# A change to a kernel

A Trainium2 kernel in Tile for eight cores. Each change is traced through the code before it is run; then its result is given, and at the end why.

## The inputs

From the reference program:

~~~python
kernel_name = 'mk_hybrid_d1_jaxref_r8_1b6fe1'
~~~

The reference program's inputs, by name, type and shape, before any split over the cores:

~~~text
L0_attn_a_hidden_states: bfloat16 [8, 256, 256]
L0_attn_a_q_a_w: bfloat16 [192, 256]
L0_attn_a_q_a_ln_w: bfloat16 [192]
L0_attn_a_q_a_ln_b: bfloat16 [192]
L0_attn_a_q_b_w: bfloat16 [2048, 192]
L0_attn_a_q_rope_w: bfloat16 [1024, 192]
L0_attn_a_kv_a_w: bfloat16 [128, 256]
L0_attn_a_kv_a_ln_w: bfloat16 [64]
L0_attn_a_kv_a_ln_b: bfloat16 [64]
L0_attn_a_kv_b_w: bfloat16 [4096, 64]
L0_attn_a_o_w: bfloat16 [256, 2048]
L0_attn_b_W_in: bfloat16 [1024, 256]
L0_attn_b_conv_w: bfloat16 [512, 512]
L0_attn_b_W_x: bfloat16 [160, 512]
L0_attn_b_W_dt: bfloat16 [512, 128]
L0_attn_b_b_dt: bfloat16 [512]
L0_attn_b_D: bfloat16 [512]
L0_attn_b_W_out: bfloat16 [256, 512]
L0_ffn_gate_cp: bfloat16 [2033]
L0_ffn_up_cp: bfloat16 [2033]
L0_ffn_down_cp: bfloat16 [2033]
~~~

## The kernel

This version passes the check below.

~~~python
import math
import ml_dtypes
import numpy as np
import concourse.bass as bass
from concourse import mybir
from concourse.masks import make_identity
F32 = mybir.dt.float32
BF = mybir.dt.bfloat16
AF = mybir.ActivationFunctionType
ALU = mybir.AluOpType
NCORES = 8
NT = 8
N_CP = 2033
N_SAMPLES = 262144
EPS = 1e-5
SCALE = 1.0 / math.sqrt(192.0)
ALLAX = ("core_a", "core_b", "hbm")
def input_shard_spec():
    return {
        "L0_attn_a_hidden_states": (ALLAX, None, None),
        "L0_attn_a_q_b_w": (ALLAX, None),
        "L0_attn_a_q_rope_w": (ALLAX, None),
        "L0_attn_a_kv_b_w": (ALLAX, None),
        "L0_attn_a_o_w": (None, ALLAX),
        "L0_attn_b_W_in": (None, "hbm"),
        "L0_attn_b_conv_w": (("core_a", "core_b"), None),
        "L0_attn_b_D": (("core_a", "core_b"),),
        "L0_attn_b_W_out": (ALLAX, None),
    }
def _spline_table():
    t = np.linspace(0.0, N_CP - 1.0, N_SAMPLES, dtype=np.float64)
    i = np.clip(np.floor(t).astype(np.int64), 0, N_CP - 2)
    f = (t - i).astype(np.float32).astype(np.float64)
    f2, f3 = f * f, f * f * f
    w = [0.5 * (-f + 2 * f2 - f3), 0.5 * (2 - 5 * f2 + 3 * f3), 0.5 * (f + 4 * f2 - 3 * f3), 0.5 * (-f2 + f3)]
    n = np.arange(N_SAMPLES)
    row, col = n // 256, n % 256
    core, p = row // 128, row % 128
    beta = np.zeros((NCORES, 128, NT, 256), np.float64)
    for k in range(4):
        idx = np.clip(i + k - 1, 0, N_CP - 1)
        tap = idx - (254 * core + 2 * p - 3)
        assert tap.min() >= 0 and tap.max() < NT
        np.add.at(beta, (core, p, tap, col), w[k])
    return beta.reshape(NCORES * 128, NT * 256).astype(ml_dtypes.bfloat16)
def _rope_tables():
    inv = 1.0 / 10000.0 ** (np.arange(0, 64, 2, dtype=np.float32) / 64)
    fr = np.outer(np.arange(256, dtype=np.float32), inv)
    emb = np.concatenate([fr, fr], -1)
    cos, sin = np.cos(emb), np.sin(emb)
    sgn = np.concatenate([-np.ones(32), np.ones(32)])
    ssin = sin * sgn
    cq = np.concatenate([cos.T, cos.T], 0)
    sq = np.concatenate([ssin.T, ssin.T], 0)
    ck = np.concatenate([cos[:128], cos[128:]], 1)
    sk = np.concatenate([ssin[:128], ssin[128:]], 1)
    bf = ml_dtypes.bfloat16
    return np.concatenate([cq, sq], 1).astype(bf), np.concatenate([ck, sk], 1).astype(bf)
def _run(streams):
    live = list(streams)
    while live:
        live.sort(key=lambda st: st[0])
        dt = next(live[0][1], None)
        if dt is None:
            live.pop(0)
        else:
            live[0][0] += dt
def kernel(tc, ins, outs):
    nc = tc.nc
    I = {k.replace("L0_", ""): v for k, v in ins.items()}
    out = outs[0]
    V, S, G, T = nc.vector, nc.scalar, nc.gpsimd, nc.tensor
    ENG = mybir.EngineType
    beta_d = nc.inline_tensor(_spline_table(), name="beta_tab")
    rq_np, rk_np = _rope_tables()
    ropeq_d = nc.inline_tensor(rq_np, name="ropeq_tab")
    ropek_d = nc.inline_tensor(rk_np, name="ropek_tab")
    zero_d = nc.inline_tensor(np.zeros((4, 15), ml_dtypes.bfloat16), name="zero_tab")
    cpd = nc.dram_tensor("cp_pad", [3 * 2048 + 15], BF)
    with tc.sbuf_pool(name="wp", bufs=1) as W, tc.sbuf_pool(name="wk", bufs=2) as K, \
            tc.psum_pool(name="ps", bufs=1) as PS, tc.manual_schedule():
        def st(shape, dt, name):
            return W.tile(shape, dt, name=name)
        def bank(i, dt=F32):
            return PS.tile([128, 512] if dt == F32 else [128, 1024], dt, name="b%d" % i, tag="b%d" % i, bufs=1)
        rs_ = st([96, 2, 256], BF, "rs")
        ra = st([96, 8, 512], BF, "ra")
        qs = st([96, 2, 128], BF, "qs")
        qa = st([96, 8, 256], BF, "qa")
        vs = st([128, 256], BF, "vs")
        va = st([128, 8, 256], BF, "va")
        fs = st([128, 768], BF, "fs")
        fa = st([128, 8, 768], BF, "fa")
        bs = st([128, 384], BF, "bs")
        ba = st([128, 8, 384], BF, "ba")
        os_ = st([128, 2, 256], BF, "os")
        oa = [st([128, 8, 256], BF, "oa%d" % b) for b in range(2)]
        x = st([128, 2, 256], BF, "x")
        qbw = st([128, 2, 192], BF, "qbw")
        kvbw = st([128, 4, 64], BF, "kvbw")
        qrw = st([128, 192], BF, "qrw")
        qaw = st([96, 2, 256], BF, "qaw")
        kvaw = st([128, 256], BF, "kvaw")
        ropek = st([128, 256], BF, "ropek")
        ow = st([128, 2, 256], BF, "ow")
        qlw = st([96, 2], BF, "qlw")
        qlb = st([96, 2], BF, "qlb")
        klw = st([128, 1], BF, "klw")
        klb = st([128, 1], BF, "klb")
        cw = st([128, 3, NT], BF, "cw")
        beta = st([128, NT, 256], BF, "beta")
        wix = st([128, 4, 128], BF, "wix")
        wiz = st([128, 128], BF, "wiz")
        cvw = st([128, 512], BF, "cvw")
        wo = st([32, 512], BF, "wo")
        dvec = st([128, 1], BF, "dvec")
        ropeq = st([128, 512], BF, "ropeq")
        nc.sync.dma_start(out=x[:], in_=I["attn_a_hidden_states"][0].rearrange("(b p) h -> p b h", p=128))
        nc.sync.dma_start(out=qrw[:], in_=I["attn_a_q_rope_w"][:, :])
        nc.sync.dma_start(out=qbw[:], in_=I["attn_a_q_b_w"].rearrange("(h d) l -> d h l", d=128))
        nc.sync.dma_start(out=kvbw[:], in_=I["attn_a_kv_b_w"].rearrange("(h d) l -> d h l", d=128))
        nc.sync.dma_start(out=qaw[:], in_=I["attn_a_q_a_w"].rearrange("(c p) h -> p c h", p=96))
        nc.sync.dma_start(out=kvaw[:], in_=I["attn_a_kv_a_w"][:, :])
        nc.sync.dma_start(out=ow[:], in_=I["attn_a_o_w"].rearrange("(c p) d -> p c d", p=128))
        nc.sync.dma_start(out=ropek[:], in_=ropek_d[:, :])
        pid = nc.sync.partition_id()
        with nc.allow_non_contiguous_dma(reason="per-partition norm vectors"):
            nc.sync.dma_start(out=qlw[:], in_=I["attn_a_q_a_ln_w"].rearrange("(c p) -> p c", p=96))
            nc.sync.dma_start(out=qlb[:], in_=I["attn_a_q_a_ln_b"].rearrange("(c p) -> p c", p=96))
        ident = st([128, 128], BF, "ident")
        make_identity(nc, ident[:])
        for m, nm in enumerate(("ffn_gate_cp", "ffn_up_cp", "ffn_down_cp")):
            G.dma_start(out=cpd[15 + 2048 * m:15 + 2048 * m + N_CP].rearrange("(o n) -> o n", o=1), in_=I[nm].rearrange("(o n) -> o n", o=1))
        G.dma_start(out=bass.AP(cpd, 0, [[2048, 4], [1, 15]]), in_=zero_d[:, :])
        nc.sync.dma_start(out=cw[:], in_=bass.AP(cpd, pid * 254 + 12, [[2, 128], [2048, 3], [1, NT]]))
        nc.sync.dma_start(out=ropeq[:], in_=ropeq_d[:, :])
        nc.sync.dma_start(out=beta[:], in_=beta_d[bass.ds(pid * 128, 128), :].rearrange("p (j h) -> p j h", j=NT))
        nc.sync.dma_start(out=cvw[:], in_=I["attn_b_conv_w"][:, :])
        nc.sync.dma_start(out=wiz[:], in_=I["attn_b_W_in"][bass.ds((pid // 2) * 128 + 512, 128), :])
        nc.sync.dma_start(out=wix[:], in_=I["attn_b_W_in"][0:512, :].rearrange("(c p) h -> p c h", p=128))
        mhalf = st([128, 1], F32, "mhalf")
        V.memset(mhalf[:], -0.5)
        epst = st([128, 1], F32, "epst")
        V.memset(epst[:], EPS)
        ones = st([128, 1], F32, "ones")
        V.memset(ones[:], 1.0)
        kle = st([128, 4], F32, "kle")
        V.memset(kle[:, 0:1], 1.0)
        V.memset(kle[:, 1:2], 0.0)
        V.memset(kle[:, 2:3], 1.0)
        V.memset(kle[:, 3:4], 0.0)
        qlf = st([96, 4], F32, "qlf")
        warm = st([128, 1], F32, "warm")
        S.activation(warm[:], ones[:], AF.Sqrt, bias=epst[:])
        perm = st([128, 256], BF, "perm")
        for h in range(2):
            V.tensor_copy(perm[:, h * 64:h * 64 + 64], ident[:, (1 - h) * 64:(1 - h) * 64 + 64])
            for u in range(2):
                d0, s0 = 128 + h * 64 + u * 32, (1 - h) * 64 + (1 - u) * 32
                V.tensor_copy(perm[:, d0:d0 + 32], ident[:, s0:s0 + 32])
        def rstd_pow(mv):
            ve = K.tile([128, 1], F32, name="ve")
            V.tensor_scalar(ve[:], mv[:, 1:2], EPS, None, op0=ALU.add)
            rs = K.tile([128, 1], F32, name="rs")
            G.tensor_tensor(rs[:], ve[:], mhalf[:], op=ALU.pow)
            return rs
        def rstd_sqrt(mv, n):
            sd = K.tile([128, n], F32, name="sd%d" % n)
            S.activation(sd[:], mv[:, :, 1], AF.Sqrt, bias=epst[:])
            rs = K.tile([128, n], F32, name="rq%d" % n)
            V.reciprocal(rs[:], sd[:])
            return rs
        def stats(src, dst):
            s6 = K.tile([128, 6], F32, name="s6")
            V.bn_stats(s6[:], src)
            V.bn_aggr(dst, s6[:])
        with tc.collective(replica_groups=[list(range(NCORES))],
                           shared_outs=[qa[:], va[:], fa[:], ba[:], oa[0][:], oa[1][:], ra[:]], sems=7) as cc:
            def bcast(i, dst, src):
                inc = cc.remote_dma_broadcast_einops(dst, src, remote_sem=cc.sems[i], repeat="R p f -> S p R f")
                cc.wait_inc(cc.sems[i], inc, acquire=[dst])
            def busy(n):
                pz = bank(7)
                for _ in range(n):
                    T.matmul(pz[:], lhsT=ident[:], rhs=x[:].rearrange("p b h -> p (b h)"), start=True, stop=True)
            pr = bank(4, BF)
            for c in range(2):
                for k in range(2):
                    T.transpose(pr[0:96, c * 256 + k * 128:c * 256 + k * 128 + 128], qrw[:, c * 96:c * 96 + 96], perm[:, k * 128:k * 128 + 128])
            S.activation(rs_[:].rearrange("p c f -> p (c f)"), pr[0:96, 0:512], AF.Copy)
            bcast(6, ra[:], rs_[:].rearrange("p c f -> p (c f)"))
            mvx = st([128, 2, 2], F32, "mvx")
            rx = st([128, 2], F32, "rx")
            sx = st([128, 2], F32, "sx")
            for b in range(2):
                stats(x[:, b, :], mvx[:, b, :])
                S.activation(sx[:, b:b + 1], mvx[:, b, 1:2], AF.Sqrt, bias=epst[:])
            pa = bank(3)
            for c in range(2):
                for h in range(2):
                    T.matmul(pa[0:96, c * 128 + h * 64:c * 128 + h * 64 + 64], lhsT=qbw[:, h, c * 96:c * 96 + 96],
                             rhs=kvbw[:, 2 * h, :], start=True, stop=True)
            S.activation(qs[:].rearrange("p c f -> p (c f)"), pa[0:96, 0:256], AF.Copy)
            bcast(0, qa[:], qs[:].rearrange("p c f -> p (c f)"))
            G.dma_start(out=klw[0:64, :], in_=I["attn_a_kv_a_ln_w"].rearrange("(p o) -> p o", o=1))
            G.dma_start(out=klb[0:64, :], in_=I["attn_a_kv_a_ln_b"].rearrange("(p o) -> p o", o=1))
            G.dma_start(out=dvec[:], in_=I["attn_b_D"].rearrange("(p o) -> p o", o=1))
            G.dma_start(out=wo[:], in_=I["attn_b_W_out"][:, :])
            xn = st([128, 2, 256], BF, "xn")
            for b in range(2):
                V.reciprocal(rx[:, b:b + 1], sx[:, b:b + 1])
                V.tensor_scalar(xn[:, b, :], x[:, b, :], mvx[:, b, 0:1], rx[:, b:b + 1], op0=ALU.subtract, op1=ALU.mult)
            pw = bank(0, BF)
            wat = st([128, 2, 320], BF, "wat")
            for hb in range(2):
                for c in range(2):
                    T.transpose(pw[:, hb * 320 + c * 96:hb * 320 + c * 96 + 96], qaw[:, c, hb * 128:hb * 128 + 128], ident[0:96, 0:96])
                T.transpose(pw[:, hb * 320 + 192:hb * 320 + 320], kvaw[:, hb * 128:hb * 128 + 128], ident[:])
            S.activation(wat[:].rearrange("p a b -> p (a b)"), pw[:, 0:640], AF.Copy)
            xt = st([128, 2, 256], BF, "xt")
            for b in range(2):
                px = bank(5 + b, BF)
                for hb in range(2):
                    T.transpose(px[:, hb * 128:hb * 128 + 128], xn[:, b, hb * 128:hb * 128 + 128], ident[:])
                V.tensor_copy(xt[:, :, b * 128:b * 128 + 128], px[:, 0:256].rearrange("p (a s) -> p a s", a=2))
            qn = st([128, 2, 192], BF, "qn")
            kc = st([128, 2, 193], BF, "kc")
            V.memset(kc[:, :, 192:193], 1.0)
            V.tensor_copy(qlf[:, 0:2], qlw[:])
            V.tensor_copy(qlf[:, 2:4], qlb[:])
            mvq = st([128, 2, 2], F32, "mvq")
            mvk = st([128, 2, 2], F32, "mvk")
            plk = bank(2)
            plq = bank(1)
            plq1 = bank(4)
            for b in range(2):
                for hb in range(2):
                    T.matmul((plq, plq1)[b][:, 0:192], lhsT=xt[:, hb, b * 128:b * 128 + 128], rhs=wat[:, hb, 0:192], start=(hb == 0), stop=(hb == 1))
            for b in range(2):
                for hb in range(2):
                    T.matmul(plk[:, b * 128:b * 128 + 128], lhsT=xt[:, hb, b * 128:b * 128 + 128], rhs=wat[:, hb, 192:320], start=(hb == 0), stop=(hb == 1))
            pr2 = bank(3, BF)
            for h in range(2):
                for c in range(2):
                    T.transpose(pr2[:, h * 256 + c * 128:h * 256 + c * 128 + 128], ow[:, c, h * 128:h * 128 + 128], ident[:])
            busy(5)
            for b in range(2):
                stats((plq, plq1)[b][:, 0:192], mvq[:, b, :])
            sq = K.tile([128, 2], F32, name="sdq")
            S.activation(sq[:], mvq[:, :, 1], AF.Sqrt, bias=epst[:])
            for b in range(2):
                stats(plk[:, b * 128:b * 128 + 64], mvk[:, b, :])
            sk_ = K.tile([128, 2], F32, name="sdk")
            S.activation(sk_[:], mvk[:, :, 1], AF.Sqrt, bias=epst[:])
            rq = K.tile([128, 2], F32, name="rqq")
            V.reciprocal(rq[:], sq[:])
            nmq = K.tile([128, 1], F32, name="nmq")
            V.scalar_tensor_tensor(out=nmq[:], in0=mvq[:, 1, 0:1], scalar=-1.0, in1=rq[:, 1:2], op0=ALU.mult, op1=ALU.mult)
            S.activation(qn[:, 1, :], plq1[:, 0:192], AF.Identity, scale=rq[:, 1:2], bias=nmq[:])
            V.tensor_scalar(qn[:, 0, :], plq[:, 0:192], mvq[:, 0, 0:1], rq[:, 0:1], op0=ALU.subtract, op1=ALU.mult)
            pq = [bank(6, BF), bank(0, BF)]
            for b in (1, 0):
                for c in range(2):
                    T.transpose(pq[c][0:96, b * 128:b * 128 + 128], qn[:, b, c * 96:c * 96 + 96], ident[:])
            rk = K.tile([128, 2], F32, name="rqk")
            V.reciprocal(rk[:], sk_[:])
            nmk = K.tile([128, 2], F32, name="nmk")
            V.scalar_tensor_tensor(out=nmk[:], in0=mvk[:, :, 0], scalar=-1.0, in1=rk[:], op0=ALU.mult, op1=ALU.mult)
            for b in range(2):
                S.activation(kc[:, b, 128:192], plk[:, b * 128:b * 128 + 64], AF.Identity, scale=rk[:, b:b + 1], bias=nmk[:, b:b + 1])
            owt = st([128, 2, 256], BF, "owt")
            qt = st([96, 2, 256], BF, "qt")
            V.tensor_scalar(qt[:, 0, :], pq[0][0:96, 0:256], qlf[:, 0:1], qlf[:, 2:3], op0=ALU.mult, op1=ALU.add)
            S.activation(qt[:, 1, :], pq[1][0:96, 0:256], AF.Identity, scale=qlf[:, 1:2], bias=qlf[:, 3:4])
            S.activation(kc[:, :, 0:64], kc[:, :, 128:192], AF.Copy)
            busy(2)
            ck = ropek[:, 0:128].rearrange("p (b d) -> p b d", b=2)
            sk = ropek[:, 128:256].rearrange("p (b d) -> p b d", b=2)
            pkv = plk[:, 0:256].rearrange("p (b d) -> p b d", b=2)
            k1 = K.tile([128, 2, 64], BF, name="k1")
            k2 = K.tile([128, 2, 64], BF, name="k2")
            V.tensor_tensor(k1[:], pkv[:, :, 64:128], ck, op=ALU.mult)
            V.tensor_tensor(k2[:, :, 0:32], pkv[:, :, 96:128], sk[:, :, 0:32], op=ALU.mult)
            V.tensor_tensor(k2[:, :, 32:64], pkv[:, :, 64:96], sk[:, :, 32:64], op=ALU.mult)
            V.tensor_tensor(kc[:, :, 64:128], k1[:], k2[:], op=ALU.add)
            for e in range(2):
                h = slice(64 * e, 64 * e + 64)
                for i, v in enumerate((klw, klb)):
                    V.tensor_copy(kle[h, 2 * e + i:2 * e + i + 1], v[0:64, :])
            for v in (klw, klb):
                V.tensor_copy(v[64:128, :], v[0:64, :])
            dg = st([128, NT, 3, 128], BF, "dg")
            cwb = st([128, NT * 3], BF, "cwb")
            G.tensor_copy(cwb[:].rearrange("p (j m) -> p j m", m=3), cw[:].rearrange("p m j -> p j m"))
            G.affine_select(out=dg[:].rearrange("p j m r -> p (j m) r"),
                            in_=cwb[:].unsqueeze(2).to_broadcast([128, NT * 3, 128]),
                            compare_op=ALU.is_equal, fill=0.0, base=0, pattern=[[0, NT * 3], [-1, 128]], channel_multiplier=1)
            kt = st([128, 2, 256], BF, "kt")
            def keys_t():
                pk = [bank(6, BF), bank(5, BF)]
                for e in range(2):
                    for b in range(2):
                        T.transpose(pk[e][:, b * 128:b * 128 + 128], kc[:, b, e * 64:e * 64 + 128], ident[:])
                V.tensor_scalar(kt[:, 0, :], pk[0][:, 0:256], kle[:, 0:1], kle[:, 1:2], op0=ALU.mult, op1=ALU.add)
                S.activation(kt[:, 1, :], pk[1][:, 0:256], AF.Identity, scale=kle[:, 2:3], bias=kle[:, 3:4])
            def prep_v():
                S.activation(owt[:].rearrange("p a b -> p (a b)"), pr2[:, 0:512], AF.Copy)
                pv = bank(5)
                for h in range(2):
                    T.matmul(pv[h * 64:h * 64 + 64, 0:256], lhsT=kvbw[:, 2 * h + 1, :], rhs=owt[:, h, :], start=True, stop=True)
                S.activation(vs[:], pv[:, 0:256], AF.Copy)
                bcast(1, va[:], vs[:])
            def prep_b():
                cvd = st([128, 512], BF, "cvd")
                V.tensor_scalar(cvd[:], cvw[:], dvec[:, 0:1], None, op0=ALU.mult)
                pc = bank(0, BF)
                for k in range(4):
                    T.transpose(pc[:, k * 128:k * 128 + 128], cvd[:, k * 128:k * 128 + 128], ident[:])
                T.transpose(pc[:, 512:640], wiz[:], ident[:])
                for k in range(4):
                    T.transpose(pc[:, 640 + k * 32:640 + k * 32 + 32], wo[:, k * 128:k * 128 + 128], ident[0:32, 0:32])
                cvt = st([128, 4, 128], BF, "cvt")
                V.tensor_copy(cvt[:].rearrange("p a b -> p (a b)"), pc[:, 0:512])
                V.tensor_copy(bs[:, 128:384], pc[:, 512:768])
                yield
                pm = bank(2)
                for k in range(4):
                    T.matmul(pm[:, 0:128], lhsT=wix[:, k, :], rhs=cvt[:, k, :], start=(k == 0), stop=(k == 3))
                V.tensor_copy(bs[:, 0:128], pm[:, 0:128])
                bcast(3, ba[:], bs[:])
                yield
            def prep_f():
                for hb in range(2):
                    pf = bank(7)
                    for j in range(NT):
                        T.matmul(pf[:, 0:384], lhsT=beta[:, j, hb * 128:hb * 128 + 128], rhs=dg[:, j, :, :].rearrange("p m r -> p (m r)"),
                                 start=(j == 0), stop=(j == NT - 1))
                        if j == 3:
                            yield
                    S.activation(fs[:, hb * 384:hb * 384 + 256], pf[:, 0:256], AF.Copy)
                    S.activation(fs[:, hb * 384 + 256:hb * 384 + 384].rearrange("p (q d) -> p q d", q=4),
                                 pf[:, 256:384].rearrange("p (d q) -> p q d", q=4), AF.Copy)
                    if hb == 1:
                        bcast(2, fa[:], fs[:])
                    yield
            qav = qa[:].rearrange("p r (c f) -> p r c f", c=2)
            rav = ra[:].rearrange("p r (c f) -> p r c f", c=2)
            qe = st([128, 8, 256], BF, "qe")
            qo = st([128, 8, 256], BF, "qo")
            ctxT = st([128, 8, 256], BF, "ctxT")
            rcs = st([128, 32], F32, "rcs")
            x1 = st([128, 2, 256], F32, "x1")
            x2 = st([128, 2, 256], F32, "x2")
            x3 = st([128, 2, 256], F32, "x3")
            cosb = ropeq[:, 0:256].unsqueeze(1).to_broadcast([128, 2, 256])
            sinb = ropeq[:, 256:512].unsqueeze(1).to_broadcast([128, 2, 256])
            v2 = lambda t: t.rearrange("p (u s) -> p u s", u=2)
            def q_mm(d, k):
                p_ = bank(k)
                for u in range(2):
                    for c in range(2):
                        T.matmul(p_[:, u * 256:u * 256 + 256], lhsT=(qav[:, 2 * d + u, c, :], rav[:, 2 * d + u, c, 0:128], rav[:, 2 * d + u, c, 128:256])[k], rhs=qt[:, c, :],
                                 start=(c == 0), stop=(c == 1))
                return p_
            def q_abs(d):
                p_ = q_mm(d, 0)
                g2 = slice(2 * d, 2 * d + 2)
                S.activation(qe[0:64, g2, :], v2(p_[0:64, :]), AF.Copy)
                S.activation(qo[64:128, g2, :], v2(p_[64:128, :]), AF.Copy)
            def q_rope(d, eng, between=None):
                g2 = slice(2 * d, 2 * d + 2)
                ts = []
                for k, tab in ((1, cosb), (2, sinb)):
                    p_ = q_mm(d, k)
                    t_ = K.tile([128, 2, 256], BF, name="t%d" % k)
                    V.tensor_tensor(t_[:], v2(p_[:]), tab, op=ALU.mult)
                    ts.append(t_)
                    if between is not None:
                        between[k - 1]()
                eng.tensor_tensor(qo[0:64, g2, :], ts[0][0:64], ts[1][0:64], op=ALU.add)
                eng.tensor_tensor(qe[64:128, g2, :], ts[0][64:128], ts[1][64:128], op=ALU.add)
            def scores(p):
                pts = []
                for e in range(2):
                    ps_ = bank(3 + e)
                    for kb in range(2):
                        T.matmul(ps_[:, kb * 256:kb * 256 + 256], lhsT=kt[:, e, kb * 128:kb * 128 + 128], rhs=(qe, qo)[e][:, p, :], start=True, stop=True)
                    pt_ = K.tile([128, 2, 256], BF, name="pt", bufs=6)
                    S.activation(pt_[:].rearrange("p a b -> p (a b)"), ps_[:], AF.Exp, scale=SCALE)
                    pts.append(pt_)
                return pts
            def pvals(p, pts):
                pc_ = bank(5)
                for e in range(2):
                    for qb in range(2):
                        o0 = (qb * 2 + e) * 65
                        for kb in range(2):
                            T.matmul(pc_[:, o0:o0 + 65], lhsT=pts[e][:, kb, qb * 128:qb * 128 + 128], rhs=kc[:, kb, 128:193], start=(kb == 0), stop=(kb == 1))
                pcv = pc_[:, 0:260].rearrange("p (g f) -> p g f", f=65)
                rc = rcs[:, 4 * p:4 * p + 4].unsqueeze(2)
                V.reciprocal(rc, pcv[:, :, 64:65])
                cx = K.tile([128, 4, 64], BF, name="cx", bufs=3)
                V.tensor_tensor(cx[:], pcv[:, :, 0:64], rc.to_broadcast([128, 4, 64]), op=ALU.mult)
                return cx
            def ctx_t(p, cx):
                px_ = bank(6, BF)
                cxf = cx[:].rearrange("p g f -> p (g f)")
                for qb in range(2):
                    T.transpose(px_[:, qb * 128:qb * 128 + 128], cxf[:, qb * 128:qb * 128 + 128], ident[:])
                dst = ctxT[:, p, :] if isinstance(p, int) else ctxT[:, p, :].rearrange("p o q -> p (o q)")
                V.tensor_scalar(dst, px_[:, 0:256], klw[:, 0:1], klb[:, 0:1], op0=ALU.mult, op1=ALU.add)
            def o_mm(po, p):
                for b in range(2):
                    T.matmul(po[b][:, 0:256], lhsT=ctxT[:, p, b * 128:b * 128 + 128], rhs=va[:, p, :], start=(p == 0), stop=(p == 7))
            def x1_add(po, b):
                V.tensor_tensor(x1[:, b, :], po[b][:, 0:256], x[:, b, :], op=ALU.add)
            def attention():
                q_rope(0, V, [lambda: q_abs(0), keys_t])
                S.activation(warm[:], ones[:], AF.Exp)
                q_rope(1, G)
                prep_v()
                pb_, pf_ = prep_b(), prep_f()
                pts, cxs = {}, {}
                po = None
                for p in range(11):
                    d = p // 2 + 2
                    if p < 8:
                        pts[p] = scores(p)
                    if p == 0:
                        q_abs(1)
                    if d < 4:
                        if p % 2 == 0:
                            q_rope(d, G)
                        else:
                            q_abs(d)
                    if 1 <= p < 5:
                        next(pf_)
                    if 1 <= p <= 8:
                        cxs[p - 1] = pvals(p - 1, pts.pop(p - 1))
                    if p == 8:
                        S.activation(warm[:], ones[:], AF.Silu)
                    if p in (6, 7):
                        next(pb_)
                    if 2 <= p <= 9:
                        ctx_t(p - 2, cxs.pop(p - 2))
                    if p == 5:
                        po = [bank(7), bank(1)]
                        o_mm(po, 0)
                        o_mm(po, 1)
                    if p >= 5:
                        o_mm(po, p - 3)
                return po
            def attention_max():
                with tc.For_i(0, 8) as p:
                    pcx = bank(5)
                    for e in range(2):
                        for qb in range(2):
                            ps_ = bank(3)
                            T.matmul(ps_[:, 0:256], lhsT=(qe, qo)[e][:, bass.ds(p, 1), qb * 128:qb * 128 + 128].rearrange("p o q -> p (o q)"), rhs=kt[:, e, :], start=True, stop=True)
                            mx = K.tile([128, 1], F32, name="mx")
                            V.reduce_max(mx[:], ps_[:, 0:256], axis=mybir.AxisListType.X)
                            nm = K.tile([128, 1], F32, name="nm")
                            V.tensor_scalar(nm[:], mx[:], -SCALE, None, op0=ALU.mult)
                            pe = K.tile([128, 256], BF, name="pe")
                            S.activation(pe[:], ps_[:, 0:256], AF.Exp, scale=SCALE, bias=nm[:])
                            pp = bank(4, BF)
                            for kb in range(2):
                                T.transpose(pp[:, kb * 128:kb * 128 + 128], pe[:, kb * 128:kb * 128 + 128], ident[:])
                            pet = K.tile([128, 256], BF, name="pet")
                            V.tensor_copy(pet[:], pp[:, 0:256])
                            o0 = (qb * 2 + e) * 65
                            for kb in range(2):
                                T.matmul(pcx[:, o0:o0 + 65], lhsT=pet[:, kb * 128:kb * 128 + 128], rhs=kc[:, kb, 128:193], start=(kb == 0), stop=(kb == 1))
                    pcv = pcx[:, 0:260].rearrange("p (g f) -> p g f", f=65)
                    rc = K.tile([128, 4], F32, name="rcm")
                    V.reciprocal(rc[:].unsqueeze(2), pcv[:, :, 64:65])
                    cx = K.tile([128, 4, 64], BF, name="cx", bufs=3)
                    V.tensor_tensor(cx[:], pcv[:, :, 0:64], rc[:].unsqueeze(2).to_broadcast([128, 4, 64]), op=ALU.mult)
                    ctx_t(bass.ds(p, 1), cx)
                po = [bank(7), bank(1)]
                for p in range(8):
                    o_mm(po, p)
                for b in range(2):
                    x1_add(po, b)
            fav = fa[:].rearrange("p r (b f) -> p r b f", b=2)
            bav = ba[:].rearrange("p r (k f) -> p r k f", k=3)
            BANKS = ((6, 3, 0, 1), (5, 4, 2, 7))
            hts = [st([128, 2, 128], BF, "ht%d" % b) for b in range(2)]
            its = [st([128, 8, 128], BF, "it%d" % b) for b in range(2)]
            def norm(b, xin, plain):
                mv = K.tile([128, 1, 2], F32, name="mv")
                stats(xin[:, b, :], mv[:, 0, :])
                yield 0.5
                rs = rstd_sqrt(mv, 1) if plain else rstd_pow(mv[:, 0, :])
                yield 0.65
                xn_ = K.tile([128, 256], BF, name="xnb")
                V.tensor_scalar(xn_[:], xin[:, b, :], mv[:, 0, 0:1], rs[:, 0:1], op0=ALU.subtract, op1=ALU.mult)
                yield 0.35
                pt = bank(BANKS[b][0], BF)
                for hb in range(2):
                    T.transpose(pt[:, hb * 128:hb * 128 + 128], xn_[:, hb * 128:hb * 128 + 128], ident[:])
                yield 0.3
                S.activation(hts[b][:], pt[:, 0:256].rearrange("p (a s) -> p a s", a=2), AF.Copy)
                yield 0.4
            def gated(b, xin, xout, nblk, gate_l, up_l, down_r):
                ht, it_ = hts[b], its[b]
                tb, gb, ub, db = BANKS[b]
                def proj(bk, wl, j):
                    p_ = bank(bk)
                    for u in range(4):
                        for hb in range(2):
                            T.matmul(p_[:, u * 128:u * 128 + 128], lhsT=wl(j + u, hb), rhs=ht[:, hb, :], start=(hb == 0), stop=(hb == 1))
                    return p_
                def act(pg, pu, j):
                    sg = K.tile([128, 512], BF, name="sg", bufs=4)
                    S.activation(sg[:], pg[:], AF.Silu)
                    yield 0.5
                    V.tensor_tensor(it_[:, j:j + 4, :].rearrange("p a b -> p (a b)"), pu[:], sg[:], op=ALU.mult)
                n4 = nblk // 4
                pgs, pus = [None] * n4, [None] * n4
                pgs[0] = proj(gb, gate_l, 0)
                yield 0.45
                pus[0] = proj(ub, up_l, 0)
                yield from act(pgs[0], pus[0], 0)
                if n4 > 1:
                    pgs[1] = proj(tb, gate_l, 4)
                    yield 0.45
                    pus[1] = proj(gb, up_l, 4)
                    yield from act(pgs[1], pus[1], 4)
                pd = bank(db)
                for j in range(nblk):
                    if j == nblk - 4:
                        yield 0.6
                    T.matmul(pd[:, 0:256], lhsT=it_[:, j, :], rhs=down_r(j), start=(j == 0), stop=(j == nblk - 1))
                yield 0.6
                V.tensor_tensor(xout, pd[:, 0:256], xin[:, b, :], op=ALU.add)
                yield 0.4
            def ffn(b, xin, xout):
                yield from gated(b, xin, xout, 8,
                                 lambda j, hb: fav[:, j, hb, 0:128],
                                 lambda j, hb: fav[:, j, hb, 128:256],
                                 lambda j: fav[:, :, j % 2, 256 + (j // 2) * 32:256 + (j // 2) * 32 + 32])
            def mixer(b):
                yield from gated(b, x2, x3[:, b, :], 4,
                                 lambda j, hb: bav[:, 2 * j + hb, 1, :],
                                 lambda j, hb: bav[:, 2 * j + hb, 0, :],
                                 lambda j: bav[:, :, 2, j * 32:j * 32 + 32])
            def final(b):
                yield from norm(b, x3, False)
                yield from ffn(b, x3, os_[:, b, :])
                bcast(4 + b, oa[b][:], os_[:, b, :])
                nc.sync.dma_start(out=out[:, b * 128:b * 128 + 128, :].rearrange("r p h -> p r h"), in_=oa[b][:])
            def before(b, plain):
                yield from norm(b, x1, plain)
                yield from ffn(b, x1, x2[:, b, :])
                yield from norm(b, x2, plain)
                if b == 0:
                    yield from mixer(0)
                if plain:
                    S.activation(warm[:], ones[:], AF.Silu)
            def after(b):
                if b == 1:
                    yield from mixer(1)
                yield from final(b)
            flag = st([1, 1], mybir.dt.int32, "flag")
            regs = []
            def check():
                m = st([128, 4], F32, "m")
                V.tensor_reduce(m[:, 0:1], rcs[:], axis=mybir.AxisListType.X, op=ALU.max)
                V.tensor_reduce(m[:, 1:2], rcs[:], axis=mybir.AxisListType.X, op=ALU.min)
                V.tensor_scalar(m[:, 2:3], m[:, 0:1], 1e30, None, op0=ALU.is_gt)
                V.tensor_scalar(m[:, 3:4], m[:, 1:2], 1e-30, None, op0=ALU.is_lt)
                yield 0.5
                pb = bank(7)
                T.matmul(pb[0:1, 0:2], lhsT=ones[:], rhs=m[:, 2:4], start=True, stop=True)
                yield 0.3
                fsum = st([1, 1], F32, "fsum")
                V.tensor_reduce(fsum[:], pb[0:1, 0:2], axis=mybir.AxisListType.X, op=ALU.add)
                V.tensor_copy(flag[:], fsum[:])
                yield 3.5
                regs.append(nc.values_load(flag[:], min_val=0, max_val=256))
            po = attention()
            def first(b):
                x1_add(po, b)
                yield 0.35
                yield from before(b, False)
            _run([[0.0, first(0)], [2.7, first(1)], [0.9, check()]])
            with tc.If(regs[0] > 0):
                attention_max()
                for b in range(2):
                    _run([[0.0, before(b, True)]])
            _run([[0.0, after(0)], [0.0, after(1)]])
~~~

## The check

Each version is built for the chip and then run in the instruction-level simulator with its race detector on. The run must end, and the outputs must be finite and agree with the reference within bounds. A version can fail by a data race, a semaphore race, a deadlock, NaN or inf, wrong values, a read of memory that it has not written, or a refusal by the build. The simulator fills memory that was never written with NaN and refuses most reads of bytes that still belong to an earlier tile. Tile gives a tile its slot at its first write; tiles of one tag take their slots in the order in which the code first writes them, while other ready work may be reordered; a deadlock over slots is found when the kernel is built.

## Change 1, to the kernel above

~~~diff
--- before.py
+++ after.py
@@ -121,12 +121,12 @@
         nc.sync.dma_start(out=kvbw[:], in_=I["attn_a_kv_b_w"].rearrange("(h d) l -> d h l", d=128))
         nc.sync.dma_start(out=qaw[:], in_=I["attn_a_q_a_w"].rearrange("(c p) h -> p c h", p=96))
         nc.sync.dma_start(out=kvaw[:], in_=I["attn_a_kv_a_w"][:, :])
-        nc.sync.dma_start(out=ow[:], in_=I["attn_a_o_w"].rearrange("(c p) d -> p c d", p=128))
-        nc.sync.dma_start(out=ropek[:], in_=ropek_d[:, :])
-        pid = nc.sync.partition_id()
         with nc.allow_non_contiguous_dma(reason="per-partition norm vectors"):
             nc.sync.dma_start(out=qlw[:], in_=I["attn_a_q_a_ln_w"].rearrange("(c p) -> p c", p=96))
             nc.sync.dma_start(out=qlb[:], in_=I["attn_a_q_a_ln_b"].rearrange("(c p) -> p c", p=96))
+        pid = nc.sync.partition_id()
+        nc.sync.dma_start(out=ropek[:], in_=ropek_d[:, :])
+        nc.sync.dma_start(out=ow[:], in_=I["attn_a_o_w"].rearrange("(c p) d -> p c d", p=128))
         ident = st([128, 128], BF, "ident")
         make_identity(nc, ident[:])
         for m, nm in enumerate(("ffn_gate_cp", "ffn_up_cp", "ffn_down_cp")):
@@ -180,7 +180,7 @@
                 inc = cc.remote_dma_broadcast_einops(dst, src, remote_sem=cc.sems[i], repeat="R p f -> S p R f")
                 cc.wait_inc(cc.sems[i], inc, acquire=[dst])
             def busy(n):
-                pz = bank(7)
+                pz = bank(3)
                 for _ in range(n):
                     T.matmul(pz[:], lhsT=ident[:], rhs=x[:].rearrange("p b h -> p (b h)"), start=True, stop=True)
             pr = bank(4, BF)
@@ -239,11 +239,11 @@
             for b in range(2):
                 for hb in range(2):
                     T.matmul(plk[:, b * 128:b * 128 + 128], lhsT=xt[:, hb, b * 128:b * 128 + 128], rhs=wat[:, hb, 192:320], start=(hb == 0), stop=(hb == 1))
-            pr2 = bank(3, BF)
+            pr2 = bank(7, BF)
             for h in range(2):
                 for c in range(2):
                     T.transpose(pr2[:, h * 256 + c * 128:h * 256 + c * 128 + 128], ow[:, c, h * 128:h * 128 + 128], ident[:])
-            busy(5)
+            busy(4)
             for b in range(2):
                 stats((plq, plq1)[b][:, 0:192], mvq[:, b, :])
             sq = K.tile([128, 2], F32, name="sdq")
@@ -273,6 +273,7 @@
             V.tensor_scalar(qt[:, 0, :], pq[0][0:96, 0:256], qlf[:, 0:1], qlf[:, 2:3], op0=ALU.mult, op1=ALU.add)
             S.activation(qt[:, 1, :], pq[1][0:96, 0:256], AF.Identity, scale=qlf[:, 1:2], bias=qlf[:, 3:4])
             S.activation(kc[:, :, 0:64], kc[:, :, 128:192], AF.Copy)
+            S.activation(warm[:], ones[:], AF.Exp)
             busy(2)
             ck = ropek[:, 0:128].rearrange("p (b d) -> p b d", b=2)
             sk = ropek[:, 128:256].rearrange("p (b d) -> p b d", b=2)
@@ -287,8 +288,6 @@
                 h = slice(64 * e, 64 * e + 64)
                 for i, v in enumerate((klw, klb)):
                     V.tensor_copy(kle[h, 2 * e + i:2 * e + i + 1], v[0:64, :])
-            for v in (klw, klb):
-                V.tensor_copy(v[64:128, :], v[0:64, :])
             dg = st([128, NT, 3, 128], BF, "dg")
             cwb = st([128, NT * 3], BF, "cwb")
             G.tensor_copy(cwb[:].rearrange("p (j m) -> p j m", m=3), cw[:].rearrange("p m j -> p j m"))
@@ -303,32 +302,39 @@
                         T.transpose(pk[e][:, b * 128:b * 128 + 128], kc[:, b, e * 64:e * 64 + 128], ident[:])
                 V.tensor_scalar(kt[:, 0, :], pk[0][:, 0:256], kle[:, 0:1], kle[:, 1:2], op0=ALU.mult, op1=ALU.add)
                 S.activation(kt[:, 1, :], pk[1][:, 0:256], AF.Identity, scale=kle[:, 2:3], bias=kle[:, 3:4])
+                for v in (klw, klb):
+                    V.tensor_copy(v[64:128, :], v[0:64, :])
             def prep_v():
                 S.activation(owt[:].rearrange("p a b -> p (a b)"), pr2[:, 0:512], AF.Copy)
+                yield
                 pv = bank(5)
                 for h in range(2):
                     T.matmul(pv[h * 64:h * 64 + 64, 0:256], lhsT=kvbw[:, 2 * h + 1, :], rhs=owt[:, h, :], start=True, stop=True)
                 S.activation(vs[:], pv[:, 0:256], AF.Copy)
                 bcast(1, va[:], vs[:])
+                yield
+            cvd = st([128, 512], BF, "cvd")
+            def cvd_mul():
+                V.tensor_scalar(cvd[:], cvw[:], dvec[:, 0:1], None, op0=ALU.mult)
             def prep_b():
-                cvd = st([128, 512], BF, "cvd")
-                V.tensor_scalar(cvd[:], cvw[:], dvec[:, 0:1], None, op0=ALU.mult)
-                pc = bank(0, BF)
+                pc = bank(4, BF)
                 for k in range(4):
                     T.transpose(pc[:, k * 128:k * 128 + 128], cvd[:, k * 128:k * 128 + 128], ident[:])
                 T.transpose(pc[:, 512:640], wiz[:], ident[:])
                 for k in range(4):
                     T.transpose(pc[:, 640 + k * 32:640 + k * 32 + 32], wo[:, k * 128:k * 128 + 128], ident[0:32, 0:32])
                 cvt = st([128, 4, 128], BF, "cvt")
-                V.tensor_copy(cvt[:].rearrange("p a b -> p (a b)"), pc[:, 0:512])
-                V.tensor_copy(bs[:, 128:384], pc[:, 512:768])
-                yield
+                S.activation(cvt[:].rearrange("p a b -> p (a b)"), pc[:, 0:512], AF.Copy)
+                S.activation(bs[:, 128:384], pc[:, 512:768], AF.Copy)
+                busy(3)
+                yield 0.9
                 pm = bank(2)
                 for k in range(4):
                     T.matmul(pm[:, 0:128], lhsT=wix[:, k, :], rhs=cvt[:, k, :], start=(k == 0), stop=(k == 3))
-                V.tensor_copy(bs[:, 0:128], pm[:, 0:128])
+                S.activation(bs[:, 0:128], pm[:, 0:128], AF.Copy)
                 bcast(3, ba[:], bs[:])
-                yield
+                busy(3)
+                yield 0.1
             def prep_f():
                 for hb in range(2):
                     pf = bank(7)
@@ -349,9 +355,6 @@
             qo = st([128, 8, 256], BF, "qo")
             ctxT = st([128, 8, 256], BF, "ctxT")
             rcs = st([128, 32], F32, "rcs")
-            x1 = st([128, 2, 256], F32, "x1")
-            x2 = st([128, 2, 256], F32, "x2")
-            x3 = st([128, 2, 256], F32, "x3")
             cosb = ropeq[:, 0:256].unsqueeze(1).to_broadcast([128, 2, 256])
             sinb = ropeq[:, 256:512].unsqueeze(1).to_broadcast([128, 2, 256])
             v2 = lambda t: t.rearrange("p (u s) -> p u s", u=2)
@@ -409,47 +412,53 @@
                     T.transpose(px_[:, qb * 128:qb * 128 + 128], cxf[:, qb * 128:qb * 128 + 128], ident[:])
                 dst = ctxT[:, p, :] if isinstance(p, int) else ctxT[:, p, :].rearrange("p o q -> p (o q)")
                 V.tensor_scalar(dst, px_[:, 0:256], klw[:, 0:1], klb[:, 0:1], op0=ALU.mult, op1=ALU.add)
-            def o_mm(po, p):
+            res = []
+            def res_start():
+                res[:] = [bank(7), bank(1)]
                 for b in range(2):
-                    T.matmul(po[b][:, 0:256], lhsT=ctxT[:, p, b * 128:b * 128 + 128], rhs=va[:, p, :], start=(p == 0), stop=(p == 7))
-            def x1_add(po, b):
-                V.tensor_tensor(x1[:, b, :], po[b][:, 0:256], x[:, b, :], op=ALU.add)
+                    T.matmul(res[b][:, 0:256], lhsT=ident[:], rhs=x[:, b, :], start=True, stop=False)
+            def o_mm(p):
+                for b in range(2):
+                    T.matmul(res[b][:, 0:256], lhsT=ctxT[:, p, b * 128:b * 128 + 128], rhs=va[:, p, :], start=False, stop=(p == 7))
             def attention():
                 q_rope(0, V, [lambda: q_abs(0), keys_t])
-                S.activation(warm[:], ones[:], AF.Exp)
                 q_rope(1, G)
-                prep_v()
-                pb_, pf_ = prep_b(), prep_f()
+                pf_, pv_ = prep_f(), prep_v()
+                next(pv_)
                 pts, cxs = {}, {}
-                po = None
                 for p in range(11):
                     d = p // 2 + 2
                     if p < 8:
                         pts[p] = scores(p)
                     if p == 0:
                         q_abs(1)
+                    if p == 1:
+                        next(pv_)
                     if d < 4:
                         if p % 2 == 0:
                             q_rope(d, G)
                         else:
                             q_abs(d)
-                    if 1 <= p < 5:
-                        next(pf_)
                     if 1 <= p <= 8:
                         cxs[p - 1] = pvals(p - 1, pts.pop(p - 1))
+                    if 2 <= p < 6:
+                        next(pf_)
                     if p == 8:
                         S.activation(warm[:], ones[:], AF.Silu)
-                    if p in (6, 7):
-                        next(pb_)
                     if 2 <= p <= 9:
                         ctx_t(p - 2, cxs.pop(p - 2))
-                    if p == 5:
-                        po = [bank(7), bank(1)]
-                        o_mm(po, 0)
-                        o_mm(po, 1)
-                    if p >= 5:
-                        o_mm(po, p - 3)
-                return po
+                    if p == 4:
+                        cvd_mul()
+                    if p == 6:
+                        res_start()
+                        o_mm(0)
+                        o_mm(1)
+                    if p == 7:
+                        o_mm(2)
+                        o_mm(3)
+                    if p > 7:
+                        o_mm(p - 4)
+                o_mm(7)
             def attention_max():
                 with tc.For_i(0, 8) as p:
                     pcx = bank(5)
@@ -477,83 +486,79 @@
                     cx = K.tile([128, 4, 64], BF, name="cx", bufs=3)
                     V.tensor_tensor(cx[:], pcv[:, :, 0:64], rc[:].unsqueeze(2).to_broadcast([128, 4, 64]), op=ALU.mult)
                     ctx_t(bass.ds(p, 1), cx)
-                po = [bank(7), bank(1)]
+                res_start()
                 for p in range(8):
-                    o_mm(po, p)
-                for b in range(2):
-                    x1_add(po, b)
+                    o_mm(p)
             fav = fa[:].rearrange("p r (b f) -> p r b f", b=2)
             bav = ba[:].rearrange("p r (k f) -> p r k f", k=3)
-            BANKS = ((6, 3, 0, 1), (5, 4, 2, 7))
+            BANKS = ((6, 3, 0), (5, 4, 2))
             hts = [st([128, 2, 128], BF, "ht%d" % b) for b in range(2)]
             its = [st([128, 8, 128], BF, "it%d" % b) for b in range(2)]
-            def norm(b, xin, plain):
+            def norm(b, plain):
+                src = res[b][:, 0:256]
                 mv = K.tile([128, 1, 2], F32, name="mv")
-                stats(xin[:, b, :], mv[:, 0, :])
-                yield 0.5
+                stats(src, mv[:, 0, :])
+                yield 0.6
                 rs = rstd_sqrt(mv, 1) if plain else rstd_pow(mv[:, 0, :])
-                yield 0.65
+                yield 0.85
                 xn_ = K.tile([128, 256], BF, name="xnb")
-                V.tensor_scalar(xn_[:], xin[:, b, :], mv[:, 0, 0:1], rs[:, 0:1], op0=ALU.subtract, op1=ALU.mult)
-                yield 0.35
+                V.tensor_scalar(xn_[:], src, mv[:, 0, 0:1], rs[:, 0:1], op0=ALU.subtract, op1=ALU.mult)
+                yield 0.45
                 pt = bank(BANKS[b][0], BF)
                 for hb in range(2):
                     T.transpose(pt[:, hb * 128:hb * 128 + 128], xn_[:, hb * 128:hb * 128 + 128], ident[:])
                 yield 0.3
                 S.activation(hts[b][:], pt[:, 0:256].rearrange("p (a s) -> p a s", a=2), AF.Copy)
                 yield 0.4
-            def gated(b, xin, xout, nblk, gate_l, up_l, down_r):
+            def gated(b, nblk, gate_l, up_l, down_r):
                 ht, it_ = hts[b], its[b]
-                tb, gb, ub, db = BANKS[b]
-                def proj(bk, wl, j):
-                    p_ = bank(bk)
-                    for u in range(4):
+                turn = [0]
+                def proj(wl, j):
+                    p_ = bank(BANKS[b][(turn[0] + 1) % 3])
+                    turn[0] += 1
+                    for u in range(2):
                         for hb in range(2):
                             T.matmul(p_[:, u * 128:u * 128 + 128], lhsT=wl(j + u, hb), rhs=ht[:, hb, :], start=(hb == 0), stop=(hb == 1))
                     return p_
-                def act(pg, pu, j):
-                    sg = K.tile([128, 512], BF, name="sg", bufs=4)
-                    S.activation(sg[:], pg[:], AF.Silu)
-                    yield 0.5
-                    V.tensor_tensor(it_[:, j:j + 4, :].rearrange("p a b -> p (a b)"), pu[:], sg[:], op=ALU.mult)
-                n4 = nblk // 4
-                pgs, pus = [None] * n4, [None] * n4
-                pgs[0] = proj(gb, gate_l, 0)
-                yield 0.45
-                pus[0] = proj(ub, up_l, 0)
-                yield from act(pgs[0], pus[0], 0)
-                if n4 > 1:
-                    pgs[1] = proj(tb, gate_l, 4)
-                    yield 0.45
-                    pus[1] = proj(gb, up_l, 4)
-                    yield from act(pgs[1], pus[1], 4)
-                pd = bank(db)
-                for j in range(nblk):
-                    if j == nblk - 4:
-                        yield 0.6
-                    T.matmul(pd[:, 0:256], lhsT=it_[:, j, :], rhs=down_r(j), start=(j == 0), stop=(j == nblk - 1))
-                yield 0.6
-                V.tensor_tensor(xout, pd[:, 0:256], xin[:, b, :], op=ALU.add)
+                def down(j):
+                    for u in range(2):
+                        T.matmul(res[b][:, 0:256], lhsT=it_[:, j + u, :], rhs=down_r(j + u), start=False, stop=(j + u == nblk - 1), skip_group_check=True)
+                for j in range(0, nblk, 2):
+                    pg = proj(gate_l, j)
+                    yield 0.27
+                    sg = K.tile([128, 256], BF, name="sg", bufs=4)
+                    S.activation(sg[:], pg[:, 0:256], AF.Silu)
+                    pu = proj(up_l, j)
+                    if j >= 4:
+                        down(j - 4)
+                    yield 0.27
+                    V.tensor_tensor(it_[:, j:j + 2, :].rearrange("p a b -> p (a b)"), pu[:, 0:256], sg[:], op=ALU.mult)
+                yield 0.15
+                if nblk > 2:
+                    down(nblk - 4)
                 yield 0.4
-            def ffn(b, xin, xout):
-                yield from gated(b, xin, xout, 8,
+                down(nblk - 2)
+                yield 0.35
+            def ffn(b):
+                yield from gated(b, 8,
                                  lambda j, hb: fav[:, j, hb, 0:128],
                                  lambda j, hb: fav[:, j, hb, 128:256],
                                  lambda j: fav[:, :, j % 2, 256 + (j // 2) * 32:256 + (j // 2) * 32 + 32])
             def mixer(b):
-                yield from gated(b, x2, x3[:, b, :], 4,
+                yield from gated(b, 4,
                                  lambda j, hb: bav[:, 2 * j + hb, 1, :],
                                  lambda j, hb: bav[:, 2 * j + hb, 0, :],
                                  lambda j: bav[:, :, 2, j * 32:j * 32 + 32])
             def final(b):
-                yield from norm(b, x3, False)
-                yield from ffn(b, x3, os_[:, b, :])
+                yield from norm(b, False)
+                yield from ffn(b)
+                V.tensor_copy(os_[:, b, :], res[b][:, 0:256])
                 bcast(4 + b, oa[b][:], os_[:, b, :])
                 nc.sync.dma_start(out=out[:, b * 128:b * 128 + 128, :].rearrange("r p h -> p r h"), in_=oa[b][:])
             def before(b, plain):
-                yield from norm(b, x1, plain)
-                yield from ffn(b, x1, x2[:, b, :])
-                yield from norm(b, x2, plain)
+                yield from norm(b, plain)
+                yield from ffn(b)
+                yield from norm(b, plain)
                 if b == 0:
                     yield from mixer(0)
                 if plain:
@@ -571,20 +576,16 @@
                 V.tensor_scalar(m[:, 2:3], m[:, 0:1], 1e30, None, op0=ALU.is_gt)
                 V.tensor_scalar(m[:, 3:4], m[:, 1:2], 1e-30, None, op0=ALU.is_lt)
                 yield 0.5
-                pb = bank(7)
+                pb = bank(0)
                 T.matmul(pb[0:1, 0:2], lhsT=ones[:], rhs=m[:, 2:4], start=True, stop=True)
                 yield 0.3
                 fsum = st([1, 1], F32, "fsum")
                 V.tensor_reduce(fsum[:], pb[0:1, 0:2], axis=mybir.AxisListType.X, op=ALU.add)
                 V.tensor_copy(flag[:], fsum[:])
-                yield 3.5
+                yield 2.0
                 regs.append(nc.values_load(flag[:], min_val=0, max_val=256))
-            po = attention()
-            def first(b):
-                x1_add(po, b)
-                yield 0.35
-                yield from before(b, False)
-            _run([[0.0, first(0)], [2.7, first(1)], [0.9, check()]])
+            attention()
+            _run([[0.0, before(0, False)], [2.6, before(1, False)], [0.05, prep_b()], [1.3, check()]])
             with tc.If(regs[0] > 0):
                 attention_max()
                 for b in range(2):
~~~

### Trace

1. The hunks, in diff order.
- Input loads on `nc.sync` are reordered (`ow`, `ropek`, `qlw`, `qlb`, `pid`).
- `busy` moves from bank 7 to bank 3, and `pr2` moves from bank 3 to bank 7; `busy(5)` becomes `busy(4)`.
- The Exp warm-up moves earlier, and the upper-half copies of `klw`/`klb` move into `keys_t`.
- `prep_v` becomes a generator. `cvd` moves out of `prep_b`, and `prep_b` uses banks 4, 2 and 3, ScalarE copies and numeric yields.
- `x1`, `x2` and `x3` vanish. `res` (banks 7 and 1) holds the residual, seeded by an identity matmul.
- The `attention` loop is retimed, and `attention_max` calls `res_start()` again.
- `norm`, `gated`, `ffn`, `mixer` and `final` work on `res`; `BANKS` has three entries per half.
- `check` uses bank 0, and `_run` gains `prep_b`.

2. Early loads. Every moved DMA still writes the same tile before its first reader in code, and `pid` is still set before `cw`, `beta` and `wiz` use it. This closes.

3. Bank 3 and bank 7 in the early part. `pa` (bank 3) is last read by `S.activation(qs[:]...)`, before `busy(4)` takes bank 3. `busy(2)` and then `scores` follow. `pr2` (bank 7) must survive until `owt` is written. That copy is in the first part of `prep_v`, run by `next(pv_)` before the loop, and bank 7 is next taken by `pf` at p=2. No tile is read after its successor is written.

4. Do the `klw` rows 64 to 127 exist before use? `keys_t` writes them during `q_rope(0, ...)`, and the first `ctx_t` is at p=2. The `kle` copies use only `v[0:64, :]`. Closed by `V.tensor_copy(v[64:128, :], v[0:64, :])`.

5. Generators driven by `next`. `prep_v` yields twice and is advanced twice, so `bcast(1, ...)` is reached at p=1. Its bank 5 `pv` is copied out before `pvals(0)` takes bank 5. `prep_f` yields four times and is advanced at p=2, 3, 4, 5; the fourth reaches `bcast(2, ...)`. `pf` of bank 7 is read by ScalarE by then, and `res_start` takes bank 7 at p=6. Bank 1 was last used by `q_rope(3)` at p=2.

6. Loop indices. At p=6, `o_mm(0)` and `o_mm(1)` run, with `ctx_t(4)` already issued. At p=7 they are 2 and 3. At p=8, 9 and 10 they are 4, 5 and 6, then `o_mm(7)`. `ctx_t(7)` is at p=9. All eight terms are added once.

7. Accumulation flags. The seed matmul has `start=True` and covers all 128 partitions by 256 columns. The Trainium skill's PSUM page states that such a matmul clears the bank's bits, overwrites and sets its own, and that later matmuls without the flag add. Nothing else lives in banks 7 and 1 afterwards: `BANKS` names 6, 3, 0 and 5, 4, 2, and `check` uses 0. The stop flag has no effect on the bits, so `down` after `stop=(p == 7)` still adds; `skip_group_check=True` covers the group test. The bf16 identity product reproduces `x`. Mid-sequence VectorE reads by `stats` are ordered by Tile against the bank.

8. `gated` by hand, b=0, nblk=8. Projections take banks 3, 0, 6, 3, 0, 6, 3, 0. At j=0, `pg` is bank 3 and `pu` bank 0; at j=2, `pg` is bank 6 and `pu` bank 3, after the Silu of j=0 was issued; at j=6, `pg` is bank 3 and `pu` bank 0. `down(0)` runs at j=4, `down(2)` at j=6, then `down(4)` and `down(6)`. With nblk=4 only `down(0)` and `down(2)` run. Every block is added once. `pt` in bank 6 is read into `hts` before j=2.

9. `_run` by hand, since another stream could ask for the bank of a tile held over a yield.
- t=0: stats of half 0. t=0.05: `pc` in bank 4, copies, `busy(3)` in bank 3. t=0.6: the power.
- t=0.95: `pm` in bank 2, `bcast(3)`, `busy(3)`. t=1.05: `prep_b` ends.
- t=1.3: `check` begins. t=1.45: normalise. t=1.8: `pb` in bank 0. t=1.9: `pt` in bank 6. t=2.1: `pb` is read.
- t=2.6: half 0's first projection in bank 3, and half 1 starts; half 0 reaches bank 0 at 2.87.

The bank uses do not overlap. A bare yield would drop a stream in `_run`, since `None` means finished; `prep_b` now yields 0.9 and 0.1, so both parts run, and `ba` is sent before `mixer(0)`.

10. Operands. `norm` reads one PSUM tensor per VectorE instruction; the product of `pu` and `sg` has one PSUM input; GpSimd gets only SBUF (`ve`, `mhalf`). `cvd` is written by `cvd_mul` at p=4, before `prep_b` transposes it. `os_` is written from `res` before its broadcast.

11. The riskiest place: `res_start()` inside `tc.If(regs[0] > 0)`. It runs `res[:] = [bank(7), bank(1)]`, so `after(0)` and `after(1)` are traced against tiles whose first write is inside the branch. With ordinary inputs the flag is 0 and the branch is skipped. Are the bytes right? Each tag has `bufs=1` and a whole-bank shape, so the new tile has the old one's address. The skipped branch leaves the sum of x, attention and FFN, and for half 0 the mixer too, in place, and the has-written bits stay set.

12. Could that read be refused as another tile's data? The skipped first write means the bytes were last written through the earlier handle. Whether the ownership rule follows the run-time path or the address given at build time is not in the printed lines. Ordering has the same shape: a reader after the `If` depends on writers inside it, and the join must keep order when it is skipped. The earlier version also relied on that for `hts` and `x2`, though with one tile each; the printed lines leave this open.

13. Weighing. Bank order, indices, yields, flags and operands close. The one open point is the re-created `res` handle across the skipped branch, which would show as a refused read; with one slot per tag the address and content are right, closed as far as the lines go by `tag="b%d" % i, bufs=1`. A pass is the forecast, with G as the main alternative.

Verdict before the run: it passes the check (chance of passing: 62 in 100).

### Result

The version read memory that it had not written, or went out of bounds.

~~~text
concourse.bass_interp.WorkerFailure: Worker process crashed during simulation: 2 (exit code 1), 3 (exit code 1), 4 (exit code 1), 5 (exit code 1), 7 (exit code 1), 8 (exit code 1)
Worker 2 raised RuntimeError: Attempt to read data for psum tensor b7_1043 (id: 104) accessed memory that's potentially conflicting with
- b7_635 (line 85, id: 56)
(The other workers' errors are in this exception's `raised`, and on stderr.)
~~~

## Trying a fix

Step 12 named this refusal. `b7_1043` is likely the handle that `res_start()` makes inside the `If`, read by `after(0)` once the branch is skipped; `b7_635` is likely the earlier residual still owning bank 7. A repair can reseed the existing tiles, in bank 1 too; only `res_start` creates them.

~~~diff
--- before.py
+++ after.py
@@ -415,5 +415,6 @@
             res = []
             def res_start():
-                res[:] = [bank(7), bank(1)]
+                if not res:
+                    res[:] = [bank(7), bank(1)]
                 for b in range(2):
                     T.matmul(res[b][:, 0:256], lhsT=ident[:], rhs=x[:, b, :], start=True, stop=False)
~~~

The first call makes both tiles and writes them unconditionally; the call under the `If` only repeats the seed with `start=True`, so `after` reads the same handles whether or not the branch runs. The tiles now live across the branch, where nothing else asks for bank 7 or 1, so no slot deadlock should arise. What remains is a group test on the second seed, or a fault in the late phase that the refused read hid. Chance of passing: 84 in 100.

The patched version passed the check.

The passing run bears out that re-creating the residual tiles in the branch was the fault. The message names only bank 7, and the run does not test bank 1 apart. Reseeding the existing tiles is one repair, not the only possible one: the version before the change consumed its re-created tiles inside the branch. With ordinary inputs the branch is likely skipped, so the second seed was likely built but not executed, and the patched version was not run on a chip. The guard cures the fault: readers after the join use tiles whose first writes always run. It gives up no part of the change, and no other tile needs the same mending.

## Why change 1 failed

The stated check and the message decide the case: a tile owns its slot from its first write, and most reads of bytes that an earlier tile owns are refused, as this one was. Before the change `po` was re-created in the branch too, but `x1_add(po, b)` consumed it there, so no re-created tile crossed the join.

On a chip the address is the same (`bufs=1`, whole bank), and the Trainium skill's PSUM page says bits and data persist, so the values would be right. Whether the read stays ordered after the earlier tile's matmuls when the branch is skipped is not settled; not run.

The trace in hindsight. Step 13 is the false step. Steps 11 and 12 found the exact place, and step 12 asked whether the read could be refused as another tile's data. Step 13 then closed it with `tag="b%d" % i, bufs=1`. An equal address was taken to mean equal ownership, though it is what makes the two tiles conflict.

Step 12 left open whether ownership follows the run-time path. The printed check refuses most reads of bytes that still belong to an earlier tile, and the message shows that this follows what ran: with the branch skipped, the first write that would pass the bytes to the new tile does not execute. An open question of this kind should not have been closed by step 13.

Step 12 compared `res` with `hts` and `x2`, "though with one tile each", and that difference decides the case: those are made once, outside the branch, as `res` is in the patched version.

The bank, index and time counts of steps 5, 6, 8 and 9 hold on recount.

To carry over. When a change keeps a tile live across a conditional, in PSUM or in SBUF, check that the branch does not rebind its name to a newly made tile: reads after the join then use a tile that the skipped path never wrote, even at the same address.
